# A change to a kernel

A Trainium2 kernel in raw Bass. Each change is traced through the code before it is run; then its result is given, and at the end why.

## The inputs

From the reference program:

~~~python
kernel_name = 'mk_seq_preln_d1_jaxref_r4_775e1c'
~~~

The reference program's inputs, by name, type and shape:

~~~text
L0_attn_x: float32 [16, 512, 256]
L0_attn_alpha: float32 []
L0_attn_Wq: float32 [256, 256]
L0_attn_bq: float32 [256]
L0_attn_Wk: float32 [256, 256]
L0_attn_bk: float32 [256]
L0_attn_Wv: float32 [256, 256]
L0_attn_bv: float32 [256]
L0_attn_W_o: float32 [16, 16, 16]
L0_attn_Wfc: float32 [256, 256]
L0_attn_bfc: float32 [256]
L0_ffn_W1: float32 [8, 256, 512]
L0_ffn_b1: float32 [8, 512]
L0_ffn_W3: float32 [8, 256, 512]
L0_ffn_b3: float32 [8, 512]
L0_ffn_W2: float32 [8, 512, 256]
L0_ffn_b2: float32 [8, 256]
L0_ffn_Wg: float32 [256, 8]
L0_ffn_bg: float32 [8]
L0_ffn_Wf: float32 [256, 256]
L0_ffn_bf: float32 [256]
~~~

## The kernel

This version passes the check below. Parts that the changes do not touch are left out, as marked.

~~~python
import numpy as np
import concourse.bass as bass
from concourse import mybir
from contextlib import ExitStack
F32 = mybir.dt.float32
F16 = mybir.dt.float16
BF16 = mybir.dt.bfloat16
I32 = mybir.dt.int32
U32 = mybir.dt.uint32
U16 = mybir.dt.uint16
ALU = mybir.AluOpType
ACT = mybir.ActivationFunctionType
AX = mybir.AxisListType
P = 128
B, S, D, H, HD = 16, 512, 256, 16, 16
MAX_W, MIN_W = 120, 24
HALF_MAX = MAX_W // 2
NT = S // P
NC = D // P
PAIRS = H // 2
Q = 64
NK = S // Q
ROUNDS = 2 * NK
# ... lines 24 to 27 left out
NE, HID, TOPK = 8, 512, 2
# ... lines 29 to 33 left out
META = 8
M_TOKEN, M_GATES, M_FIRST = 0, 2, 6
ROW = 2 * D + META
# ... lines 37 to 47 left out
N_MATS, MAT = 3, NC * HID
# ... lines 49 to 52 left out
def exists(b):
    return 0 <= b < B
def wait(eng, sem, value):
    if value <= 0:
        return
    eng.wait_ge(sem, value)
def wait_on_tick(nc, pool, tick, column, sem, value):
    if isinstance(value, int) and value <= 0:
        return
    pool.wait_ge(sem, value)
    nc.gpsimd.tensor_tensor(tick[:, column:column + 1], tick[:, NB:NB + 1], tick[:, NB:NB + 1], ALU.add)
LEAD_BATCHES = 2
FIRST_STEP, LAST_STEP = -1, B + 2
JOB_SLOTS = {0: ("V", 1, 0), 1: ("V", 1, 1), 2: ("T", 3, 0), 3: ("T", 3, 1), 4: ("D", -1, 0), 5: ("D", -1, 1), 6: ("QK", 3, 0),
             7: ("R", -2, 0), 9: ("QK", 3, 1), 10: ("G", -1, 0), 11: ("G", -1, 1), 12: ("QK", 3, 2), 13: ("M", 1, 0),
             14: ("G", -1, 2), 15: ("QK", 3, 3)}
def shared_bank_jobs():
# ... lines 70 to 73 left out
    for i in range(FIRST_STEP, LAST_STEP + 1):
        for n in sorted(JOB_SLOTS):
            stage, ahead, k = JOB_SLOTS[n]
# ... lines 77 to 97 left out
def loaded_expert(i):
    return (i + 1) // 2 if i % 2 and 0 <= (i + 1) // 2 < NE else None
def split_expert(i):
    return i // 2 if i % 2 == 0 and 0 <= i // 2 < NE else None
def stored_expert(i):
    return (i - 1) // 2 if i % 2 and 0 <= (i - 1) // 2 < NE else None
# ... lines 104 to 107 left out
def build_setup(nc, io, keep):
    with ExitStack() as ctx:
        def sb(name, shape, dt=F32):
            return ctx.enter_context(nc.sbuf_tensor(name, shape, dt))
        def sem(name):
            return ctx.enter_context(nc.semaphore(name))
# ... lines 114 to 142 left out
        s_w2 = [sem(f"s_w2in{p}") for p in range(2)]
        s_w2f = [sem(f"s_w2fst{p}") for p in range(2)]
        s_b2c = sem("s_b2c")
        s_b2, s_b2a, s_b2p, s_id, s_wt, s_wtc, s_wf, s_wfc, s_wcc, s_bias = (
            sem(n) for n in ("s_b2", "s_b2a", "s_b2p", "s_id", "s_wt", "s_wtc", "s_wfp", "s_wfc", "s_wcc", "s_bias"))
        s_ld, s_wo, s_wz, s_mag, s_all, s_iota, s_exp, s_exped, s_wc, s_flu = (
            sem(n) for n in ("s_ld", "s_wo", "s_wz", "s_mag", "s_all", "s_iota", "s_exp", "s_exped", "s_wc", "s_flu"))
# ... lines 150 to 152 left out
        def _(sp):
# ... lines 154 to 163 left out
            for n, dst in (("bfc", keep["bfc_row"]), ("bf", keep["bf_row"])):
                sp.dma_start(dst[:], io[n].rearrange("(a n) -> a n", a=1).to_broadcast([P, D])).then_inc(s_ld, 16)
            sp.dma_start(keep["bg_row"][:], io["bg"].rearrange("(a n) -> a n", a=1).to_broadcast([P, 8])).then_inc(s_ld, 16)
            sp.dma_start(keep["wg"][:], io["Wg"].rearrange("(c p) n -> p c n", p=P)).then_inc(s_ld, 16)
            sp.dma_start(last2[:], io["x"][:, S - 2:S, :]).then_inc(s_ld, 16)
            sp.dma_start(alpha[:], io["alpha"].to_broadcast([P, 1])).then_inc(s_ld, 16)
            for k in range(2):
                sp.dma_start(first2[:, k:k + 1], io["x"][0:1, S - 2 + k, 0:1].to_broadcast([P, 1])).then_inc(s_ld, 16)
# ... lines 172 to 182 left out
        def _(pool):
# ... lines 184 to 207 left out
            nc.gpsimd.partition_all_reduce(fluct_all[:], fluct[:], P, bass.bass_isa.ReduceOp.add).then_inc(s_all, 1)
        @block.scalar
        def _(act):
# ... lines 211 to 217 left out
            def copy_transposed(e):
                act.wait_ge(s_wt, e + 1)
                nc.scalar.activation(w2_t[e % 2][:], p_w2t[:, e % 2], ACT.Copy).then_inc(s_wtc, 1)
# ... lines 221 to 223 left out
            for e in range(NE):
# ... lines 225 to 229 left out
                nc.scalar.activation(w2f[e % 2][:], p_w2f[:, e % 2], ACT.Copy).then_inc(s_wfc, 1)
# ... lines 231 to 279 left out
        def _(dve):
# ... lines 281 to 287 left out
            nc.vector.memset(keep["fill_rows"][:, :, 2 * D:2 * D + 2].bitcast(I32), NOWHERE)
            dve.wait_ge(s_b2, 48)
            nc.vector.tensor_copy(b2_all[:], b2_t[:, :, :, None].to_broadcast([P, NC, NE, P])).then_inc(s_b2a, 1)
            for p in range(2):
                nc.vector.memset(keep["v"][p][:], 1.0)
            nc.vector.memset(keep["ks"][0][:], M_SCALE)
            dve.wait_ge(s_ld, LOADS)
            dve.drain()
            for k, n in enumerate(("q", "k", "v")):
                nc.vector.tensor_reduce(out=mag[:, k:k + 1], in_=w_in[n][:], axis=AX.XY, op=ALU.max, apply_absolute_value=True)
            for k in range(2):
                last = nc.vector.tensor_reduce(out=mag[:, M_BQ + k:M_BQ + k + 1], in_=b_cols[:, NC * k:NC * k + NC],
                                               axis=AX.X, op=ALU.max, apply_absolute_value=True)
            for k in range(2):
                last = nc.vector.tensor_reduce(out=mag[:, M_EB + NE * k:M_EB + NE * k + NE], in_=keep["b13"][:, k], axis=AX.X, op=ALU.max,
# ... lines 303 to 306 left out
            nc.vector.tensor_tensor(last2[:, 0, :], last2[:, 1, :], last2[:, 0, :], ALU.subtract)
            nc.vector.tensor_copy(sg[:, 0:1], alpha[:])
            nc.vector.tensor_tensor(first2[:, 0:1], first2[:, 1:2], first2[:, 0:1], ALU.subtract)
            dve.drain()
            nc.vector.tensor_reduce(out=fluct[0:B, :], in_=last2[:, 0, :], axis=AX.X, op=ALU.add,
                                    apply_absolute_value=True).then_inc(s_flu, 1)
            nc.vector.tensor_reduce(out=first2[:, 1:2], in_=first2[:, 0:1], axis=AX.X, op=ALU.max,
# ... lines 314 to 317 left out
            nc.vector.tensor_scalar(dist[Q:P, :], dist[Q:P, :], float(Q), None, ALU.add)
            nc.vector.tensor_copy(bv_wide[:], bv_cols[:, :, None].to_broadcast([P, NC, P]))
# ... lines 320 to 325 left out
            nc.vector.tensor_scalar(sg[:, 2:3], sg[:, 1:2], 1.0, None, ALU.add)
# ... lines 327 to 329 left out
            nc.vector.tensor_scalar(sg[:, 3:4], fluct_all[:], 1.0 / (B * D), None, ALU.mult)
            dve.drain()
            nc.vector.tensor_tensor(sg[:, 3:4], sg[:, 3:4], first2[:, 1:2], ALU.subtract)
            dve.drain()
            nc.vector.scalar_tensor_tensor(sg[:, 4:5], sg[:, 3:4], sg[:, 2:3], first2[:, 1:2], ALU.mult, ALU.add).then_inc(s_exp, 1)
# ... lines 335 to 337 left out
            for k in range(2):
                nc.vector.scalar_tensor_tensor(mag_all[:, M_BQ + k:M_BQ + k + 1], mag_all[:, M_WQ + k:M_WQ + k + 1], float(D),
                                               mag_all[:, M_BQ + k:M_BQ + k + 1], ALU.mult, ALU.add)
# ... lines 341 to 357 left out
            nc.vector.scalar_tensor_tensor(keep["unscale"][:, 3:4], mag_pow[:, M_BQ:M_BQ + 1], 1.0 / float(np.sqrt(HD)),
                                           mag_pow[:, M_BK:M_BK + 1], ALU.mult, ALU.mult)
            for k, n in enumerate(("q", "k", "v")):
                nc.vector.tensor_scalar(keep[f"w{n}_hi"][:], w_in[n][:], mag_inv[:, k:k + 1], None, ALU.mult)
            dve.drain()
            for k, n in enumerate(("q", "k", "v")):
                nc.vector.scalar_tensor_tensor(keep[f"w{n}_lo"][:], w_in[n][:], mag_inv[:, k:k + 1], keep[f"w{n}_hi"][:],
                                               ALU.mult, ALU.subtract)
            dve.wait_ge(s_exped, 2)
            nc.vector.tensor_scalar(sg[:, 6:7], sg[:, 5:6], 1.0, None, ALU.add)
# ... lines 368 to 370 left out
            nc.vector.tensor_scalar(sg[:, 7:8], sg[:, 6:7], float(MAX_W - MIN_W), float(MIN_W), ALU.mult, ALU.add)
# ... lines 372 to 376 left out
            nc.vector.tensor_tensor(keep["bfc_row"][:], p_w2t[:, 1, 1, 0:D], keep["bfc_row"][:], ALU.add)
            dve.drain()
def build_attention(nc, io, keep):
    with ExitStack() as ctx:
        def sb(name, shape, dt=F32):
            return ctx.enter_context(nc.sbuf_tensor(name, shape, dt))
        def pb(name, shape, dt=F32):
            return ctx.enter_context(nc.psum_tensor(name, shape, dt))
        def sem(name):
            return ctx.enter_context(nc.semaphore(name))
        xt = [sb(f"xt{p}", [P, NT, D]) for p in range(2)]
        xn = sb("xn", [P, NT, D])
# ... lines 389 to 395 stand in the diff
        qk_hi = sb("qk_hi", [P, 4, S], F16)
        qk_lo = sb("qk_lo", [P, 4, S], F16)
        probs = [sb(f"probs{p}", [P, 4, WIN]) for p in range(3)]
        out_t = sb("out_t", [P, 2, S])
        att_t = sb("att_t", [P, S])
# ... lines 401 to 403 left out
        m_rows = sb("m_rows", [Q, P], F16)
# ... lines 405 to 409 left out
        mv2 = sb("mv2", [P, NT, 2])
        rs2, var2 = sb("rs2", [P, NT]), sb("var2", [P, NT])
        lg, ge, gates = sb("lg", [P, NT, NE]), sb("ge", [P, NT, NE]), sb("gates", [P, NT, NE])
        gm, gs = sb("gm", [P, NT]), sb("gs", [P, NT])
        gw = [sb(f"gw{j}", [P, NT]) for j in range(TOPK)]
# ... lines 415 to 421 stand in the diff
        unscale = keep["unscale"]
        cnt_i, cnt_f = sb("cnt_i", [P, NE], I32), sb("cnt_f", [P, NE])
        first_f, fill_f = sb("first_f", [P, NE + 1]), sb("fill_f", [P, NE])
        mags, w_pow = sb("mags", [P, NE, N_MATS]), sb("w_pow", [P, NE, N_MATS])
        bound = sb("bound", [P, 2, NE])
        s_tab, s_mags, s_fill = sem("s_tab"), sem("s_mags"), sem("s_fill_first")
        w_mat = sb("w_mat", [P, N_MATS, MAT])
        w_hi, w_lo = sb("w_hi", [P, N_MATS, MAT], F16), sb("w_lo", [P, N_MATS, MAT], F16)
        w_sum = sb("w_sum", [P, N_MATS])
        w_mag, w_all, w_inv = sb("w_mag", [P, N_MATS]), sb("w_all", [P, N_MATS]), sb("w_inv", [P, N_MATS])
        w_rows = sb("w_rows", [P, P, N_MATS])
        s_magw, s_magr, s_wsum = sem("s_magw"), sem("s_magr"), sem("s_wsum")
        s_wld, s_wmag, s_wall, s_winv, s_whi, s_wlo, s_wst = (
            sem(n) for n in ("s_wld", "s_wmag", "s_wall", "s_winv", "s_whi", "s_wlo", "s_wst"))
# ... lines 436 to 438 left out
        p_sh = pb("p_sh", [P, 2, 512])
        mag_dram = nc.dram_tensor("mag_dram", [NE, P, N_MATS], F32, kind="Internal").ap()
        qk_dram = nc.dram_tensor("qk_dram", [2, 2, NC, 2, 3, Q, S], F16, kind="Internal").ap()
        s_x = [sem(f"s_x{p}") for p in range(2)]
        s_xres = sem("s_xres")
        s_stage = [sem(f"s_stage{w}") for w in range(2)]
        s_stack = [[sem(f"s_stack{gk}{p}") for p in range(2)] for gk in range(2)]
        s_mrow = sem("s_mrow")
        s_x2st, s_scat = sem("s_x2st"), sem("s_scat")
        s_lg, s_ge, s_ch, s_xo = sem("s_lg"), sem("s_ge"), sem("s_ch"), sem("s_xo")
        s_mv1, s_rs1, s_xn = sem("s_mv1"), sem("s_rs1"), sem("s_xn")
        s_mv2, s_rs2, s_x2n = sem("s_mv2"), sem("s_rs2"), sem("s_x2n")
        s_full = [sem(f"s_full{p}") for p in range(2)]
        s_free = [sem(f"s_free{p}") for p in range(2)]
        s_xh, s_qk = sem("s_xh"), sem("s_qk")
        s_sc, s_mx = sem("s_sc"), sem("s_mx")
        s_st, s_pr, s_pv = sem("s_st"), sem("s_pr"), sem("s_pv")
        s_placed = sem("s_placed")
        s_att, s_res, s_hi2, s_lo2 = sem("s_att"), sem("s_res"), sem("s_hi2"), sem("s_lo2")
        s_taken = sem("s_taken")
        block = ctx.enter_context(nc.Block())
        STACK_DMAS, STAGE_DMAS = 4, 6
        MROW_DMAS = 4
        HALF = PAIRS // 2
# ... lines 463 to 468 stand in the diff
            def load_residual(b):
                taken(sp, s_free, "D", b - 1, 1)
                sp.dma_start(x_res[:], io["x"][b].rearrange("(t p) d -> p t d", p=P)).then_inc(s_xres, 16)
            def stage(b, w):
                sp.wait_ge(s_qk, 4 * b + 2 * w + 2)
                for term, src in enumerate(((qk_hi, qk_lo, qk_hi), (qk_hi, qk_hi, qk_lo))[w]):
# ... lines 475 to 493 stand in the diff
                    p0 = Q * e + 3 * HD
                    for half in range(2):
                        sp.dma_start(qs[b % 2][p0:p0 + 1, HALF * half:HALF * half + HALF, :].rearrange("a g (k q) -> a (g k) q", q=Q),
                                     m_rows[Q // 2 * e:Q // 2 * e + Q // 2, Q * half:Q * half + Q]).then_inc(s_mrow, 16)
            def store(b):
                sp.wait_ge(s_xo, b + 1)
                sp.dma_start(io["out"][b].rearrange("(t p) d -> p t d", p=P), x2[:]).then_inc(s_x2st, 16)
            load_x(0)
            load_x(1)
            for b in range(LEAD_BATCHES):
                stage(b, 0)
# ... lines 505 to 530 stand in the diff
                        sp.dma_start(keep["w_first"][part][:], io["w_split"][0, part].rearrange("p (k c) -> p k c", k=N_MATS)).then_inc(s_mags, 16)
                    sp.dma_start(mags[:], io["w_mags"].rearrange("e p k -> p e k")).then_inc(s_mags, 16)
            sp.wait_ge(s_tab, 1)
            fill(nc, sp, io, keep, 0, s_fill)
            sp.wait_ge(s_x2st, 16 * B)
            sp.wait_ge(s_fill, 16)
        @block.gpsimd
        def _(pool):
            def rstd(var, rs):
                return nc.gpsimd.tensor_tensor(rs[:], var[:], keep["neg_half"][:], ALU.pow)
            def norm(b):
                pool.wait_ge(s_mv1, b + 1)
                wait(pool, s_xn, b)
                rstd(var1, rs1)
                pool.drain()
                nc.gpsimd.tensor_tensor(shift1[:], less1[:], rs1[:], ALU.mult).then_inc(s_rs1, 1)
            def split_qk(b, k):
                taken(pool, s_free, "QK", b, k)
# ... lines 549 to 555 stand in the diff
                nc.gpsimd.tensor_copy(words[:, :, M_TOKEN:M_TOKEN + 2].bitcast(I32)[:, :, 0], keep["token"][:])
                nc.gpsimd.tensor_copy(gate_words[:, :, 0], gw[0][:])
                nc.gpsimd.tensor_copy(gate_words[:, :, 1], gw[1][:])
                nc.gpsimd.tensor_copy(words[:, :, M_FIRST:M_FIRST + 2].bitcast(F32)[:, :, 0], first[0][:])
                pool.drain()
                for t in range(1, NT):
                    nc.gpsimd.tensor_tensor(runs[:, t + 1, :], runs[:, t, :], ranks[:, 1, t, :], ALU.add)
                    pool.drain()
                nc.gpsimd.tensor_tensor(pos[:], ranks[:, 0], runs[:, 0:NT, :], ALU.add)
                pool.drain()
                nc.gpsimd.tensor_copy(runs[:, 0, :], runs[:, NT, :])
                nc.gpsimd.tensor_tensor(pos[:], pos[:], keep["region_row"][:, None, :].to_broadcast([P, NT, NE]), ALU.add)
                nc.gpsimd.tensor_scalar(keep["token"][:], keep["token"][:], float(S), 0.0, ALU.add, ALU.add)
                pool.drain()
                for j in range(TOPK):
                    nc.gpsimd.tensor_tensor(pick2[:], one[j][:], pos[:], ALU.mult)
                    pool.drain()
                    for half in (4, 2):
                        nc.gpsimd.tensor_tensor(pick2[:, :, 0:half], pick2[:, :, 0:half], pick2[:, :, half:2 * half], ALU.add)
# ... lines 575 to 596 stand in the diff
            def second_norm(b):
                pool.wait_ge(s_mv2, b + 1)
# ... lines 599 to 605 stand in the diff
                    split_qk(b, k)
            norm(2)
            for i in STEPS:
                if exists(i + 2) and i > FIRST_STEP:
# ... lines 610 to 623 stand in the diff
                    second_norm(i - 1)
                if exists(i - 2):
                    place(i - 2)
                if exists(i):
# ... lines 628 to 639 stand in the diff
            def norm(b):
                act.wait_ge(s_rs1, b + 1)
                filled(act, s_full, "T", b - 1, 1)
                for t in range(NT):
                    last = nc.scalar.activation(xn[:, t, :], xt[b % 2][:, t, :], ACT.Identity, bias=shift1[:, t:t + 1], scale=rs1[:, t:t + 1])
                last.then_inc(s_xn, 1)
            def transposed_hi(b, c):
# ... lines 647 to 650 left out
                nc.scalar.activation(xh[b % 2][:, c, :], p_sh[:, bank, :], ACT.Copy).then_inc(s_xh, 1)
            def scaled_qk(b, k):
                bank, _, full = job("QK", b, k)
                wait(act, s_qk, 4 * b + k - 3)
                wait(act, s_stage[k // 2], 16 * STAGE_DMAS * b)
# ... lines 656 to 660 left out
            def scaled_values(b, k):
                if k == 0:
                    wait(act, s_pv, ROUNDS * (b - 2))
                bank, _, full = job("V", b, k)
                act.wait_ge(s_full[bank], full)
                nc.scalar.activation(v[b % 3][:, 4 * k:4 * k + 4, :, 0:HD].rearrange("p j u d -> p (j u) d"),
                                     p_sh[:, bank, :].rearrange("p (n d) -> p n d", d=HD), ACT.Copy, scale=unscale[:, 2:3]).then_inc(s_free[bank], 1)
            def exps(b, n):
                r = ROUNDS * b + n
                lo, hi, _ = window(n % NK)
                act.wait_ge(s_st, r + 1)
                wait(act, s_pv, r - 2)
# ... lines 673 to 675 left out
            def maxima(b):
                bank, _, full = job("M", b, 0)
                act.wait_ge(s_full[bank], full)
                wait(act, s_mrow, 16 * MROW_DMAS * b)
                nc.scalar.activation(m_rows[:], p_sh[0:Q, bank, 0:P], ACT.Copy, scale=-1.0 / M_SCALE).then_inc(s_free[bank], 1)
            def gate_operand(b, c):
                bank, _, full = job("G", b, c)
                act.wait_ge(s_full[bank], full)
# ... lines 684 to 691 stand in the diff
                if k < 2:
                    act.dma_start(w_mat[:, k, :].rearrange("p (c h) -> p c h", c=NC),
                                  io[("W1", "W3")[k]][e].rearrange("(c p) h -> p c h", p=P)).then_inc(s_wld, 16)
                else:
                    act.dma_start(w_mat[:, k, :], io["w2f"][e]).then_inc(s_wld, 16)
            def spread_magnitudes(e, k):
# ... lines 698 to 700 left out
                else:
                    act.wait_ge(s_magw, 16 * e + 16)
                    wait(act, s_wsum, e)
                    act.dma_start(w_rows[:], mag_dram[e].rearrange("(a q) k -> a q k", a=1).to_broadcast([P, P, N_MATS])).then_inc(s_magr, 16)
            def squares(e, k):
                if k == 0:
                    act.wait_ge(s_wld, 48 * e + 48)
                    wait(act, s_wst, 48 * e)
                nc.scalar.activation(w_hi[:, k, :], w_mat[:, k, :], ACT.Square, accum_out=w_mag[:, k:k + 1]).then_inc(s_wmag, 1)
            def scaled_weights(e, k):
# ... lines 711 to 713 left out
                nc.scalar.activation(w_mat[:, k, :], w_mat[:, k, :], ACT.Copy, scale=w_inv[:, k:k + 1])
                act.drain()
                nc.scalar.activation(w_hi[:, k, :], w_mat[:, k, :], ACT.Copy).then_inc(s_whi, 1)
            def copy_ranks(b):
                bank, _, full = job("R", b, 0)
                act.wait_ge(s_full[bank], full)
                wait(act, s_placed, b)
                nc.scalar.activation(ranks[:].rearrange("p a t e -> p (a t e)"), p_sh[:, bank, 0:2 * NT * NE], ACT.Copy).then_inc(s_free[bank], 1)
# ... lines 722 to 724 left out
            for b in range(LEAD_BATCHES):
                norm(b)
# ... lines 727 to 730 left out
            for i in STEPS:
                for n in range(ROUNDS):
                    if exists(i):
                        exps(i, n)
                    if exists(i + 3) and n == 0:
                        norm(i + 3)
                    if exists(i + 1):
# ... lines 738 to 741 left out
                    if exists(i + 3):
# ... lines 743 to 746 left out
                    if exists(i - 2):
                        if n == 1:
                            gate_exp(i - 2)
                        if n == 7:
                            copy_ranks(i - 2)
                    if exists(i - 1):
                        if n in (10, 11):
                            gate_operand(i - 1, n - 10)
# ... lines 755 to 763 stand in the diff
                        if n in (0, 2):
                            spread_magnitudes(split_expert(i), n // 2)
                        if n in (10, 13, 14):
                            scaled_weights(split_expert(i), (10, 13, 14).index(n))
        @block.vector
        def _(dve):
            def over_experts(x):
                return x[:, :, None].to_broadcast([P, NT, NE])
# ... lines 772 to 774 left out
            def stats(st, mv, var, s_mv):
# ... lines 776 to 779 left out
                nc.vector.tensor_scalar(var[:], mv[:, :, 1], EPS, X_SCALE ** -2, ALU.add, ALU.mult).then_inc(s_mv, 1)
            def normalise(dst, x, mv, rs):
                for t in range(NT):
                    last = nc.vector.tensor_scalar(dst[:, t, :], x[:, t, :], mv[:, t, 0:1], rs[:, t:t + 1], ALU.subtract, ALU.mult)
                return last
            def first_stats(b):
# ... lines 786 to 789 left out
                wait(dve, s_rs1, b)
                nc.vector.tensor_scalar(less1[:], mv1[:, :, 0], -1.0, None, ALU.mult)
                nc.vector.tensor_scalar(var1[:], mv1[:, :, 1], EPS, X_SCALE ** -2, ALU.add, ALU.mult).then_inc(s_mv1, 1)
# ... lines 793 to 795 left out
            def transposed_lo(b, c):
                bank, _, _ = job("T", b, c)
                dve.wait_ge(s_xh, 2 * b + c + 1)
                nc.vector.tensor_tensor(xl[b % 2][:, c, :], p_sh[:, bank, :], xh[b % 2][:, c, :],
                                        ALU.subtract).then_inc(s_free[bank], 1)
            def magnitudes(e):
                dve.wait_ge(s_magr, 16 * e + 16)
                nc.vector.tensor_reduce(out=w_sum[:], in_=w_rows[:].rearrange("p q k -> p k q"), axis=AX.X, op=ALU.max).then_inc(s_wsum, 1)
            def weight_scales(e):
                dve.wait_ge(s_wall, e + 1)
                nc.vector.tensor_scalar(w_inv[:], w_all[:], W_TINY, None, ALU.max)
# ... lines 807 to 812 left out
            def row_max(r):
                b, gk, k = r // ROUNDS, r % ROUNDS // NK, r % NK
                lo, hi, _ = window(k)
                if r % ROUNDS == 0:
                    filled(dve, s_full, "M", b - 2, 0)
                dve.wait_ge(s_sc, r + 1)
                maxes = mx[:, b % 2, 0:Q].rearrange("p (e s k) -> p e s k", e=2, k=NK)[:, :, 2 * gk:2 * gk + 2, k]
                nc.vector.tensor_reduce(out=maxes, in_=p_max[:, :, 0:2 * WIN].rearrange("p e (s w) -> p e s w", s=2)[:, :, :, 0:hi - lo],
                                        axis=AX.X, op=ALU.max).then_inc(s_mx, 1)
            def take_out(b, gk):
                if gk == 0:
                    filled(dve, s_full, "D", b - 1, 1)
                dve.wait_ge(s_pv, ROUNDS * b + NK * gk + NK)
                for half in range(2):
                    nc.vector.transpose(out_t[:, half, :], p_out[:, half, :]).then_inc(s_taken, 1)
            def divide(b, gk):
                dve.drain()
                blocks = out_t[:].rearrange("p h (c r) -> p h c r", r=32)
                nc.vector.reciprocal(sums[:], blocks[:, :, :, HD])
                dve.drain()
                nc.vector.tensor_tensor(att_t[:].rearrange("p (c h d) -> p h c d", h=2, d=HD), blocks[:, :, :, 0:HD],
                                        sums[:, :, :, None].to_broadcast([P, 2, S // 32, HD]), ALU.mult)
                dve.drain()
                nc.vector.transpose(att[:, gk, :], att_t[:]).then_inc(s_att, 1)
            def residual(b, k):
                if k == 0:
                    dve.wait_ge(s_res, b + 1)
                    wait(dve, s_x2st, 16 * b)
                bank, _, full = job("D", b, k)
                dve.wait_ge(s_full[bank], full)
                nc.vector.tensor_tensor(x2[:, 2 * k:2 * k + 2, :], p_sh[:, bank, :].rearrange("p (t d) -> p t d", t=2),
                                        x_res[:, 2 * k:2 * k + 2, :], ALU.add).then_inc(s_free[bank], 1)
            def second_norm(b):
                dve.wait_ge(s_rs2, b + 1)
# ... lines 847 to 852 stand in the diff
                nc.vector.scalar_tensor_tensor(lg[:], p_sh[:, bank, 0:NT * NE].rearrange("p (t e) -> p t e", t=NT), 1.0 / X_SCALE,
                                               keep["bg_row"][:, None, :].to_broadcast([P, NT, NE]), ALU.mult, ALU.add).then_inc(s_free[bank], 1)
                dve.drain()
                nc.vector.tensor_reduce(out=gm[:], in_=lg[:], axis=AX.X, op=ALU.max)
                dve.drain()
                nc.vector.tensor_tensor(lg[:], lg[:], over_experts(gm), ALU.subtract).then_inc(s_lg, 1)
            def softmax_gates(b):
                dve.wait_ge(s_ge, b + 1)
                nc.vector.tensor_reduce(out=gs[:], in_=ge[:], axis=AX.X, op=ALU.add)
# ... lines 862 to 865 left out
            def choose(b, j):
                dve.drain()
                if j == 0:
                    wait(dve, s_placed, b)
                nc.vector.tensor_reduce(out=gw[j][:], in_=gates[:], axis=AX.X, op=ALU.max)
# ... lines 871 to 873 left out
                nc.vector.tensor_tensor(pick[:], one[j][:], keep["expert_row"][:, None, :].to_broadcast([P, NT, NE]), ALU.mult)
                dve.drain()
                nc.vector.tensor_reduce(out=first[j][:], in_=pick[:], axis=AX.X, op=ALU.max)
# ... lines 877 to 879 left out
                if j == 0:
                    nc.vector.scalar_tensor_tensor(gates[:], one[0][:], -2.0, gates[:], ALU.mult, ALU.add)
                else:
                    nc.vector.tensor_tensor(chosen[:], one[0][:], one[1][:], ALU.add).then_inc(s_ch, 1)
            def expert_tables():
                dve.wait_ge(s_placed, B)
                table = keep["table"]
                counts = keep["runs"][:, 0, :]
                nc.vector.tensor_scalar(cnt_i[:], counts, float(FT - 1), None, ALU.add)
                nc.vector.memset(first_f[:], 0.0)
                nc.vector.scalar_tensor_tensor(fill_f[:], keep["expert_row"][:], float(REGION), counts, ALU.mult, ALU.add)
                dve.drain()
                nc.vector.tensor_scalar(cnt_i[:], cnt_i[:], FT.bit_length() - 1, None, ALU.logical_shift_right)
                nc.vector.tensor_scalar(table[:, T_FILL, :], fill_f[:], -float(REGION), None, ALU.add)
# ... lines 894 to 897 left out
                for e in range(NE):
                    nc.vector.tensor_tensor(first_f[:, e + 1:e + 2], first_f[:, e:e + 1], cnt_f[:, e:e + 1], ALU.add)
                    dve.drain()
                nc.vector.tensor_copy(table[:, T_FIRST, :], first_f[:, 0:NE]).then_inc(s_tab, 1)
            def expert_scales():
# ... lines 903 to 906 left out
                for k in range(2):
                    nc.vector.scalar_tensor_tensor(bound[:, k, :], mags[:, :, k], BOUND, keep["b_mag"][:, k, :], ALU.mult, ALU.add)
# ... lines 909 to 928 left out
            for i in STEPS:
                for n in range(ROUNDS):
                    r = max_round(i, n)
                    if r is not None:
                        row_max(r)
                    if exists(i + 3):
                        if n in (3, 4):
                            transposed_lo(i + 3, n - 3)
                    if exists(i - 2):
# ... lines 938 to 941 left out
                    if exists(i - 1):
# ... lines 943 to 948 left out
                        if n == 7:
                            dve.drain()
                            part_stats(x2, st2, range(NT))
                            stats(st2, mv2, var2, s_mv2)
                    if exists(i):
                        if n == 9:
                            take_out(i, 0)
                        if n == 10:
                            divide(i, 0)
# ... lines 958 to 963 stand in the diff
                        if n == 5:
                            magnitudes(split_expert(i))
                        if n == 8:
                            weight_scales(split_expert(i))
                    if exists(i + 4):
# ... lines 969 to 976 left out
        def _(pe):
            def shared(stage, b, k):
                bank, free, _ = job(stage, b, k)
                wait(pe, s_free[bank], free)
                return bank
            def transposes(stage, b, c, src, ready):
                bank = shared(stage, b, c)
                if c == 0:
                    pe.wait_ge(ready, b + 1)
                for t in range(NT):
                    last = nc.tensor.transpose(p_sh[:, bank, P * t:P * t + P], src[:, t, P * c:P * c + P], keep["ident"][:])
                last.then_inc(s_full[bank], 1)
            def project(b, k):
# ... lines 990 to 995 left out
                for j, (w, x) in enumerate(terms):
# ... lines 997 to 1000 left out
            def values(b, k):
                terms = [(xh, keep["wv_hi"]), (xh, keep["wv_lo"]), (xl, keep["wv_hi"])]
                bank = shared("V", b, k)
                for j in range(4):
                    q0 = Q * (4 * k + j)
                    for term, (x, w) in enumerate(terms):
                        for c in range(NC):
                            for half in range(2):
                                last = nc.tensor.matmul(p_sh[Q * half:Q * half + Q, bank, P * j:P * j + P], x[b % 2][:, c, q0:q0 + Q],
                                                        w[:, c, P * half:P * half + P], start=(term == 0 and c == 0),
                                                        stop=(term == 2 and c == NC - 1), tile_position=(0, Q * half), skip_group_check=True)
                last.then_inc(s_full[bank], 1)
            def masked_scores(scores, n, left, right, depth):
                gk, k = n // NK, n % NK
                lo, hi, off = window(k)
                for e in range(2):
                    for half in range(2):
                        out = scores[Q * half:Q * half + Q, e, 0:2 * WIN].rearrange("p (s w) -> p s w", s=2)[:, :, 0:hi - lo]
                        nc.tensor.matmul(out, keep["ident_bf"][Q * e:Q * e + Q, Q * e:Q * e + Q],
                                         keep["mask"][Q * e:Q * e + Q, None, off:off + hi - lo].to_broadcast([Q, 2, hi - lo]), start=True,
                                         stop=False, tile_position=(Q * e, Q * half), skip_group_check=True)
                for s in range(2):
                    for e in range(2):
                        for half in range(2):
                            pr, rows_of = HALF * half + 2 * gk + s, slice(Q * e, Q * e + depth)
                            last = nc.tensor.matmul(scores[Q * half:Q * half + Q, e, WIN * s:WIN * s + hi - lo],
                                                    left[rows_of, pr, Q * k:Q * k + Q], right[rows_of, pr, lo:hi], start=False, stop=True,
                                                    tile_position=(Q * e, Q * half), skip_group_check=True)
                return last
            def score_for_max(r):
                b, n = r // ROUNDS, r % ROUNDS
                if n % NK == 0:
                    pe.wait_ge(s_stack[n // NK][b % 2], 16 * STACK_DMAS * (b // 2 + 1))
                wait(pe, s_mx, r)
                masked_scores(p_max, n, qs[b % 2], ks[b % 2], 3 * HD).then_inc(s_sc, 1)
            def score_for_exp(b, n):
                if n == 0:
                    pe.wait_ge(s_mrow, 16 * MROW_DMAS * (b + 1))
                wait(pe, s_pr, ROUNDS * b + n)
                masked_scores(p_exp, n, ks[b % 2], qs[b % 2], 3 * HD + 1).then_inc(s_st, 1)
            def weigh_values(r):
                b, gk, k = r // ROUNDS, r % ROUNDS // NK, r % NK
                lo, hi, _ = window(k)
                if r % ROUNDS == 0:
                    for j in range(2):
                        taken(pe, s_free, "V", b, j)
                if k == 0:
                    wait(pe, s_taken, 2 * (2 * b + gk))
                pe.wait_ge(s_pr, r + 1)
                for g in range(4):
                    for half in range(2):
                        rows_of = slice(Q * half, Q * half + Q)
                        last = nc.tensor.matmul(p_out[32 * g:32 * g + 32, half, lo:hi], v[b % 3][rows_of, k, 4 * gk + g, :],
                                                probs[r % 3][rows_of, g, 0:hi - lo], start=(k == 0), stop=(k == NK - 1),
                                                tile_position=(Q * half, 32 * g), skip_group_check=True)
                last.then_inc(s_pv, 1)
            def transpose_max(b):
                bank = shared("M", b, 0)
                pe.wait_ge(s_mx, ROUNDS * b + ROUNDS)
# ... lines 1060 to 1091 left out
            for i in STEPS:
                for n in range(ROUNDS):
                    r = max_round(i, n)
                    if r is not None:
                        score_for_max(r)
                    if exists(i):
                        score_for_exp(i, n)
                    r = value_round(i, n)
                    if r is not None:
                        weigh_values(r)
                    if exists(i + 1):
# ... lines 1103 to 1121 left out
    def sb(name, shape, dt=F32):
        return ctx.enter_context(nc.sbuf_tensor(name, shape, dt))
    keep = {"ident": sb("ident", [P, P]), "ident_h": sb("ident_h", [P, P], F16), "bf_row": sb("bf_row", [P, D]),
            "runs": sb("runs", [P, NT + 1, NE]), "expert_row": sb("expert_row", [P, NE]), "tick": sb("tick", [P, NB + 1])}
    return keep
def build_attention_kept(nc, ctx, keep):
    def sb(name, shape, dt=F32):
        return ctx.enter_context(nc.sbuf_tensor(name, shape, dt))
# ... lines 1130 to 1146 left out
    keep["qs"] = [sb(f"qs{p}", [P, PAIRS, S], F16) for p in range(2)]
    keep["ks"] = [sb(f"ks{p}", [P, PAIRS, S], F16) for p in range(2)]
    keep["v"] = [sb(f"v{p}", [P, NK, H // 2, 2 * HD]) for p in range(3)]
    keep["mx"] = sb("mx", [P, 2, P])
def build_experts(nc, io, kept):
    with ExitStack() as ctx:
        def sb(name, shape, dt=F32):
            return ctx.enter_context(nc.sbuf_tensor(name, shape, dt))
        def pb(name, shape, dt=F32):
            return ctx.enter_context(nc.psum_tensor(name, shape, dt))
        def sem(name):
            return ctx.enter_context(nc.semaphore(name))
# ... lines 1159 to 1174 left out
        s_w = [sem(f"s_w{e}") for e in range(NE)]
        s_fill, s_rows, s_t, s_tc, s_meta = sem("s_fill"), sem("s_rows"), sem("s_t"), sem("s_tc"), sem("s_meta")
        s_h, s_t1, s_t3, s_p, s_silu, s_hi, s_lo = (sem(n) for n in ("s_h13", "s_t1", "s_t3", "s_prod", "s_silu", "s_hhi", "s_hlo"))
        s_y, s_yb, s_yw, s_sc = sem("s_y"), sem("s_yb"), sem("s_yw"), sem("s_ysc")
        s_next = sem("s_next")
# ... lines 1180 to 1188 left out
        def _(sp):
            def weights(e):
                for part in range(2):
                    sp.dma_start(w[e][part][:], io["w_split"][e, part].rearrange("p (k c) -> p k c", k=N_MATS)).then_inc(s_w[e], 16)
# ... lines 1193 to 1259 left out
        def _(act):
            def copy_parts(g):
                act.wait_ge(s_t, g + 1)
                act.wait_ge(s_h, 4 * g)
                for c in range(NC):
                    nc.scalar.activation(xt[0][:, c, :], p_t[:, 0, c, :], ACT.Copy).then_inc(s_tc, 1)
            copy_parts(0)
            def body(e, j, g):
                for m in range(KC + 1):
# ... lines 1269 to 1273 left out
                    if m >= 1:
# ... lines 1275 to 1280 left out
                        nc.scalar.activation(h[0][:, k, :], hf[k % 2][:], ACT.Copy, scale=kept["h_scale"][:, e:e + 1]).then_inc(s_hi, 1)
                copy_parts(g + 1)
                act.wait_ge(s_sc, 64 * g)
                for b in range(NB):
                    if b % 2 == 0:
                        act.wait_ge(s_yb, 2 * g + b // 2 + 1)
                    nc.scalar.activation(yw[:, b, :], y[:, b, :], ACT.Copy, scale=gate[:, b:b + 1]).then_inc(s_yw, 1)
            tiles(act, body)
        @block.vector
        def _(dve):
# ... lines 1291 to 1295 left out
            def next_words():
                dve.drain()
                nc.vector.tensor_copy(meta_next[:], tile_rows[:, :, 2 * D:ROW]).then_inc(s_next, 1)
# ... lines 1299 to 1310 left out
            def split(e, g, k):
                dve.wait_ge(s_hi, 4 * g + (k + 1))
                nc.vector.scalar_tensor_tensor(h[1][:, k, :], hf[k % 2][:], kept["h_scale"][:, e:e + 1], h[0][:, k, :],
                                               ALU.mult, ALU.subtract).then_inc(s_lo, 1)
            def body(e, j, g):
                for m in range(KC):
                    dve.wait_ge(s_h, 4 * g + (m + 1))
                    dve.wait_ge(s_silu, 4 * g + max(m - 1, 0))
                    nc.vector.tensor_scalar(t3[m % 2][:], p_h[:, m % 2, 1, :], kept["undo13"][:, 1, e:e + 1], kept["b13"][:, 1, e, m:m + 1],
                                            ALU.mult, ALU.add).then_inc(s_t3, 1)
# ... lines 1321 to 1331 left out
                for k in range(2):
                    nc.vector.scalar_tensor_tensor(y[:, 2 * k:2 * k + 2, :], p_y[:, k], kept["undo2"][:, e:e + 1],
                                                   kept["b2_rows"][:, e, None, :].to_broadcast([P, 2, D]), ALU.mult, ALU.add).then_inc(s_yb, 1)
            tiles(dve, body)
        @block.gpsimd
        def _(pool):
            def body(e, j, g):
                pool.drain()
                pool.wait_ge(s_meta, g + 1)
                for b in range(NB):
                    wait_on_tick(nc, pool, kept["tick"], b, s_yw, 4 * g + (b + 1))
                    nc.gpsimd.indirect_dma_start(out=io["out"].rearrange("b s d -> (b s) d"), out_offset=bass.IndirectOffsetOnAxis(
                        ap=meta[:, b, M_TOKEN:M_TOKEN + 2].bitcast(I32), axis=0), in_=yw[:, b, :], in_offset=None,
                        bounds_check=TOKENS - 1, oob_is_err=False, compute_op=ALU.add).then_inc(s_sc, 16)
# ... lines 1346 to 1350 left out
    def sb(name, shape, dt=F32):
        return ctx.enter_context(nc.sbuf_tensor(name, shape, dt))
# ... lines 1353 to 1361 left out
def build_program(nc, io):
    io = dict(io)
    io["routed"] = nc.dram_tensor("routed", [NE * REGION, ROW], U16, kind="Internal").ap()
    io["w2f"] = nc.dram_tensor("w2f_scratch", [NE, P, MAT], F32, kind="Internal").ap()
    io["w_split"] = nc.dram_tensor("w_split", [NE, 2, P, N_MATS * MAT], F16, kind="Internal").ap()
    io["w_mags"] = nc.dram_tensor("w_mags", [NE, P, N_MATS], F32, kind="Internal").ap()
# ... lines 1368 to 1379 left out
def kernel(**inputs):
# ... lines 1381 to 1385 left out
    arrays, io = {}, {}
    for name, given in _INS.items():
# ... lines 1388 to 1399 left out
        io[name] = nc.dram_tensor(f"in_{name}", a.shape, _mybir.dt.from_np(a.dtype), kind="ExternalInput").ap()
    io["out"] = nc.dram_tensor("out_0", [B, S, D], _mybir.dt.float32, kind="ExternalOutput").ap()
# ... lines 1402 to 1404 left out
~~~

## The check

Each version is built for the chip and then run in the instruction-level simulator with its race detector on. The run must end, and the outputs must be finite and agree with the reference within bounds. A version can fail by a data race, a semaphore race, a deadlock, NaN or inf, wrong values, a read of memory that it has not written, or a refusal by the build. The simulator fills memory that was never written with NaN and refuses most reads of bytes that still belong to an earlier tile.

## Change 1, to the kernel above

~~~diff
--- before.py
+++ after.py
@@ -389,7 +389,7 @@
         x_res = sb("x_res", [P, NT, D])
         x2 = sb("x2_sb", [P, NT, D])
         x2n = sb("x2n", [P, NT, D])
-        rows = [sb(f"rows{p}", [P, NT, ROW], F16) for p in range(2)]
+        rows = [sb(f"rows{p}", [P, NT, ROW], F16) for p in range(3)]
         xh = [sb(f"xh{p}", [P, NC, S], F16) for p in range(2)]
         xl = [sb(f"xl{p}", [P, NC, S], F16) for p in range(2)]
         qf = sb("qf", [P, 4, S])
@@ -415,7 +415,7 @@
         one = [sb(f"one{j}", [P, NT, NE]) for j in range(TOPK)]
         pick, pick2, pos = sb("pick", [P, NT, NE]), sb("pick2", [P, NT, NE]), sb("pos", [P, NT, NE])
         chosen = sb("chosen", [P, NT, NE], BF16)
-        slots = [sb(f"slots{p}", [P, TOPK, NT], I32) for p in range(2)]
+        slots = [sb(f"slots{p}", [P, TOPK, NT], I32) for p in range(3)]
         slot = sb("slot", [P, NT])
         ranks, first = sb("ranks", [P, 2, NT, NE]), [sb(f"first{j}", [P, NT]) for j in range(TOPK)]
         qs, ks, v, mx = keep["qs"], keep["ks"], keep["v"], keep["mx"]
@@ -463,6 +463,9 @@
         STEPS = range(FIRST_STEP, LAST_STEP + 1)
         @block.sync
         def _(sp):
+            def after_round(i, n):
+                if exists(i):
+                    sp.wait_ge(s_st, ROUNDS * i + n + 1)
             def load_x(b):
                 wait(sp, s_xn, b - 1)
                 sp.dma_start(xt[b % 2][:], io["x"][b].rearrange("(t p) d -> p t d", p=P)).then_inc(s_x[b % 2], 16)
@@ -475,19 +478,21 @@
                     for e in range(2):
                         sp.dma_start(qk_dram[b % 2, w, :, e, term].rearrange("g p s -> p g s"),
                                      src[Q * e:Q * e + Q, 2 * w:2 * w + 2, :]).then_inc(s_stage[w], 16)
-            def stack(b, gk):
+            def stack(b, gk, w):
+                dst = (qs, ks)[w][b % 2]
                 wait(sp, s_st, ROUNDS * (b - 2) + NK * gk + NK)
-                for w, dst in enumerate((qs, ks)):
-                    sp.wait_ge(s_stage[w], 16 * STAGE_DMAS * (b + 1))
-                    for e in range(2):
-                        src = qk_dram[b % 2, w, gk, e].rearrange("r (d h s) t -> (r d) h (s t)", d=HD, h=2)
-                        sp.dma_start(dst[b % 2][Q * e:Q * e + 3 * HD, :, :].rearrange("p (h g s) t -> p g h (s t)", h=2, g=2)[:, gk],
-                                     src).then_inc(s_stack[gk][b % 2], 16)
-            def store_weights(e):
+                sp.wait_ge(s_stage[w], 16 * STAGE_DMAS * (b + 1))
+                for e in range(2):
+                    src = qk_dram[b % 2, w, gk, e].rearrange("r (d h s) t -> (r d) h (s t)", d=HD, h=2)
+                    sp.dma_start(dst[Q * e:Q * e + 3 * HD, :, :].rearrange("p (h g s) t -> p g h (s t)", h=2, g=2)[:, gk],
+                                 src).then_inc(s_stack[gk][b % 2], 16)
+            def store_high_weights(e):
+                sp.wait_ge(s_whi, 3 * e + 3)
+                sp.dma_start(io["w_split"][e, 0], w_hi[:].rearrange("p k c -> p (k c)")).then_inc(s_wst, 16)
+                sp.dma_start(io["w_mags"][e], w_all[:]).then_inc(s_wst, 16)
+            def store_low_weights(e):
                 sp.wait_ge(s_wlo, 3 * e + 3)
-                for part, src in enumerate((w_hi, w_lo)):
-                    sp.dma_start(io["w_split"][e, part], src[:].rearrange("p k c -> p (k c)")).then_inc(s_wst, 16)
-                sp.dma_start(io["w_mags"][e], w_all[:]).then_inc(s_wst, 16)
+                sp.dma_start(io["w_split"][e, 1], w_lo[:].rearrange("p k c -> p (k c)")).then_inc(s_wst, 16)
             def store_max(b):
                 taken(sp, s_free, "M", b, 0)
                 for e in range(2):
@@ -505,26 +510,34 @@
                 load_x(b + 2)
                 stage(b, 1)
                 for gk in range(2):
-                    stack(b, gk)
+                    for w in range(2):
+                        stack(b, gk, w)
             for i in STEPS:
-                if exists(i + 4) and i > FIRST_STEP:
-                    load_x(i + 4)
+                if 2 <= i + 1 < B:
+                    stack(i + 1, 1, 0)
+                    after_round(i, 1)
+                    stack(i + 1, 1, 1)
+                if stored_expert(i) is not None:
+                    store_high_weights(stored_expert(i))
                 if exists(i + 2) and i > FIRST_STEP:
+                    after_round(i, 2)
                     stage(i + 2, 1)
+                if exists(i + 5):
+                    after_round(i, 4)
+                    load_x(i + 5)
                 if exists(i):
                     load_residual(i)
                 if stored_expert(i) is not None:
-                    store_weights(stored_expert(i))
+                    store_low_weights(stored_expert(i))
                 if exists(i + 2) and i > FIRST_STEP:
-                    stack(i + 2, 0)
+                    for w in range(2):
+                        stack(i + 2, 0, w)
+                if exists(i + 3):
+                    stage(i + 3, 0)
                 if exists(i + 1):
                     store_max(i + 1)
-                if exists(i + 3):
-                    stage(i + 3, 0)
                 if exists(i - 1):
                     store(i - 1)
-                if exists(i + 2) and i > FIRST_STEP:
-                    stack(i + 2, 1)
                 if i == B - 1:
                     sp.wait_ge(s_wst, 48 * NE)
                     for part in range(2):
@@ -549,7 +562,7 @@
                 nc.gpsimd.tensor_tensor(qk_lo[:, k, :], qf[:, k, :], qk_hi[:, k, :], ALU.subtract).then_inc(s_qk, 1)
             def place(b):
                 runs = keep["runs"]
-                words = rows[b % 2][:, :, 2 * D:ROW]
+                words = rows[b % 3][:, :, 2 * D:ROW]
                 gate_words = words[:, :, M_GATES:M_GATES + 4].bitcast(F32)
                 taken(pool, s_free, "R", b, 0)
                 nc.gpsimd.tensor_tensor(runs[:, 1, :], runs[:, 0, :], ranks[:, 1, 0, :], ALU.add)
@@ -575,22 +588,19 @@
                         pool.drain()
                     nc.gpsimd.tensor_tensor(slot[:], pick2[:, :, 0], pick2[:, :, 1], ALU.add)
                     pool.drain()
-                    last = nc.gpsimd.tensor_copy(slots[b % 2][:, j, :], slot[:])
+                    last = nc.gpsimd.tensor_copy(slots[b % 3][:, j, :], slot[:])
                 last.then_inc(s_placed, 1)
                 pool.drain()
             def scatter(b, j):
                 for t in range(NT):
                     nc.gpsimd.indirect_dma_start(out=io["routed"], out_offset=bass.IndirectOffsetOnAxis(
-                        ap=slots[b % 2][:, j, t:t + 1], axis=0), in_=rows[b % 2][:, t, :].bitcast(U16), in_offset=None).then_inc(s_scat, 16)
+                        ap=slots[b % 3][:, j, t:t + 1], axis=0), in_=rows[b % 3][:, t, :].bitcast(U16), in_offset=None).then_inc(s_scat, 16)
             def all_magnitudes(e):
                 pool.wait_ge(s_wsum, e + 1)
                 nc.gpsimd.tensor_tensor(w_all[:], w_sum[:], keep["half"][:], ALU.pow).then_inc(s_wall, 1)
             def low_weights(e, k):
                 pool.wait_ge(s_whi, 3 * e + k + 1)
                 nc.gpsimd.tensor_tensor(w_lo[:, k, :], w_mat[:, k, :], w_hi[:, k, :], ALU.subtract).then_inc(s_wlo, 1)
-            def residual_out(b):
-                pool.wait_ge(s_x2n, b + 1)
-                nc.gpsimd.tensor_tensor(x2[:], x2[:], keep["bf_row"][:, None, :].to_broadcast([P, NT, D]), ALU.add).then_inc(s_xo, 1)
             def residual_bias(b):
                 pool.wait_ge(s_xres, 16 * b + 16)
                 nc.gpsimd.tensor_tensor(x_res[:], x_res[:], keep["bfc_row"][:, None, :].to_broadcast([P, NT, D]), ALU.add).then_inc(s_res, 1)
@@ -599,7 +609,7 @@
                 rstd(var2, rs2).then_inc(s_rs2, 1)
             def low_rows(b):
                 pool.wait_ge(s_hi2, b + 1)
-                nc.gpsimd.tensor_tensor(rows[b % 2][:, :, D:2 * D], x2n[:], rows[b % 2][:, :, 0:D], ALU.subtract).then_inc(s_lo2, 1)
+                nc.gpsimd.tensor_tensor(rows[b % 3][:, :, D:2 * D], x2n[:], rows[b % 3][:, :, 0:D], ALU.subtract).then_inc(s_lo2, 1)
             for b in range(LEAD_BATCHES):
                 norm(b)
                 for k in range(4):
@@ -610,14 +620,12 @@
                     split_qk(i + 2, 3)
                 if exists(i - 2):
                     low_rows(i - 2)
-                if exists(i - 3):
-                    scatter(i - 3, 0)
-                    scatter(i - 3, 1)
                 if split_expert(i) is not None:
                     all_magnitudes(split_expert(i))
                 if stored_expert(i) is not None:
-                    for k in range(N_MATS):
-                        low_weights(stored_expert(i), k)
+                    low_weights(stored_expert(i), 2)
+                if exists(i - 3):
+                    scatter(i - 3, 0)
                 if exists(i + 3):
                     split_qk(i + 3, 0)
                 if exists(i - 1):
@@ -628,12 +636,15 @@
                     residual_bias(i)
                 if exists(i + 3):
                     split_qk(i + 3, 1)
-                if exists(i - 1):
-                    residual_out(i - 1)
+                if exists(i + 4):
+                    norm(i + 4)
                 if exists(i + 3):
                     split_qk(i + 3, 2)
-                if exists(i + 4):
-                    norm(i + 4)
+                if exists(i - 3):
+                    scatter(i - 3, 1)
+                if split_expert(i) is not None:
+                    low_weights(split_expert(i), 0)
+                    low_weights(split_expert(i), 1)
             pool.wait_ge(s_scat, 16 * TOPK * NT * B)
         @block.scalar
         def _(act):
@@ -684,8 +695,8 @@
                 nc.scalar.activation(xt2[:, c, :], p_sh[:, bank, :], ACT.Copy).then_inc(s_free[bank], 1)
             def high_rows(b):
                 act.wait_ge(s_x2n, b + 1)
-                wait(act, s_scat, 128 * (b - 1))
-                nc.scalar.activation(rows[b % 2][:, :, 0:D], x2n[:], ACT.Copy).then_inc(s_hi2, 1)
+                wait(act, s_scat, 128 * (b - 2))
+                nc.scalar.activation(rows[b % 3][:, :, 0:D], x2n[:], ACT.Copy).then_inc(s_hi2, 1)
             def load_weights(e, k):
                 if k == 0:
                     wait(act, s_wlo, 3 * e)
@@ -755,9 +766,8 @@
                         if n == 11:
                             high_rows(i - 1)
                     if loaded_expert(i) is not None:
-                        if n == 9:
-                            for k in range(N_MATS):
-                                load_weights(loaded_expert(i), k)
+                        if n in (8, 9, 10):
+                            load_weights(loaded_expert(i), n - 8)
                         if n in (13, 14, 15):
                             squares(loaded_expert(i), n - 13)
                     if split_expert(i) is not None:
@@ -847,6 +857,8 @@
                 filled(dve, s_full, "G", b - 1, 1)
                 wait(dve, s_lo2, b)
                 normalise(x2n, x2, mv2, rs2).then_inc(s_x2n, 1)
+            def residual_out(b):
+                nc.vector.tensor_tensor(x2[:], x2[:], keep["bf_row"][:, None, :].to_broadcast([P, NT, D]), ALU.add).then_inc(s_xo, 1)
             def logits(b):
                 bank, _, full = job("G", b, 2)
                 dve.wait_ge(s_full[bank], full)
@@ -958,6 +970,8 @@
                     if exists(i - 1):
                         if n == 9:
                             second_norm(i - 1)
+                        if n == 11:
+                            residual_out(i - 1)
                         if n == 15:
                             logits(i - 1)
                     if split_expert(i) is not None:
~~~

### Trace

1. Hunks, in order.
 - `rows` and `slots` go from 2 to 3 buffers: +4*520*2 = 4160 B and +2*4*4 = 32 B per partition.
 - SP gains `after_round` on `s_st`. `stack` is split by `w` (`qs`, `ks`, `s_stack`). `store_weights` is split into high (`s_whi`) and low (`s_wlo`), both on `s_wst`.
 - SP loop: `stack(.,1,.)` moves to the start of the next step, `load_x` runs one step earlier, `stage(i+3,0)` moves before `store_max`.
 - Pool: `rows`/`slots` are indexed `b % 3`; `residual_out` is removed; `scatter(.,1)`, `norm` and `low_weights` move.
 - ACT: `high_rows` waits for `s_scat` at `128 * (b - 2)`; `load_weights` is spread over rounds 8 to 10.
 - DVE: `residual_out` is added at round 11.

2. Space. The growth is 4192 B per partition. The tensor list has gaps, so no total can be formed.

3. Stack counts. Does `s_stack` still reach 64 per batch? Each `stack(b,gk,w)` issues two DMAs, so two calls give 4*16 = 64, matching `16 * STACK_DMAS * (b // 2 + 1)`. The prologue makes both calls for batches 0 and 1. The loop gives gk 0 to batch i+2 from i = 0, and gk 1 to batch i+1 from i = 1. Each batch from 2 to 15 gets each half once. Overwriting `qs`/`ks` stays behind `wait(sp, s_st, ROUNDS * (b - 2) + NK * gk + NK)`.

4. Could `after_round(i, 1)` before `stack(i+1,1,1)` deadlock? It needs `score_for_exp(i,1)`. On PE that sits behind `score_for_max` of the same rounds. `max_round` is left out. The M job for batch i+1 is in slot 13 of step i, and `transpose_max` needs all 16 maxima, so the lead is at least about two rounds; a lead of 2 to 4 puts gk 1 at rounds 4 to 6. Only a lead of 7 or more would block, and no printed line shows that.

5. `qk_dram` reuse. `stage(i+3,0)` overwrites the half read by `stack(i+1,gk,0)`. It waits `s_qk` at 4(i+3)+2, so after `split_qk(i+3,1)`, which follows the QK job of slot 9. With the lead of step 4, PE has by then waited for the full `s_stack[1]` of batch i+1. For `stage(i+2,1)`, `after_round(i,2)` follows score rounds of batch i, whose maxima waited on both stacks. On `s_stage[0]`, `stack(i+1,1,0)` asks 96(i+2) after `stage(i+2,0)` has gone out, but `stack(i+1,0,0)` on the same SP queue met that value earlier.

6. `load_x`. The prologue loads 0 to 3; i = -1 loads 4, the last is i = 10 loading 15. `load_x(4)` waits `s_xn >= 3`, given by `norm(2)` on ACT at step -1, round 0. That norm follows `s_rs1`, which follows the statistics of x[2], so `xt[0]` and `s_x[0]` are free.

7. Weights. `store_high_weights(e)` adds 32 and the low store 16, so `s_wst` is still 48 per expert, and `squares(e+1,0)` waits for all of it. Pool issues `low_weights(e,0)` and `(e,1)` at the end of the split step, behind `s_whi` from rounds 10 and 13, and `(e,2)` in the stored step. `load_weights(e+1,0)` waits `s_wlo` 3(e+1); the other two follow on ACT. No ACT round up to 13 of the split step is seen to need the pool work queued behind.

8. `residual_out` on DVE. It follows `second_norm` (the reader of `x2`) on the same engine, and `divide` drains at round 10 while i exists. Both operands are F32 in SBUF with one shape after broadcast. `store(i-1)` still waits `s_xo`, one per batch. The next write of `x2` waits for `s_x2st`.

9. `norm(i+4)` moved ahead of `split_qk(i+3,2)`. It needs `first_stats(i+4)` in step i, whose load went out in step i-1. No printed DVE line before it waits for the pool work now queued behind, so no cycle is visible.

10. Rows ring. `high_rows(b)` writes `rows[b % 3]`, last read by `scatter(b-3, .)`. Total increments for batches 0 to b-3 are 8*16*(b-2) = 128(b-2), so the constant is arithmetically right. Can other increments supply it?

11. For b = 3, ACT is in step 4, round 11, waiting `s_scat >= 128`. Pool issued `scatter(0,0)` and `scatter(0,1)` in step 3, the second near its end. In step 4 pool issues `scatter(1,0)` (64 more) before `second_norm(3)`. That gives `s_rs2`, then DVE `second_norm(3)` gives `s_x2n = 4`, which `high_rows(3)` waits for first. So `scatter(1,0)` is always issued before this wait is passed. Up to 192 increments can have been issued, and 128 can be made of `scatter(0,0)`, `scatter(1,0)` and none of `scatter(0,1)`.

12. Does anything finish `scatter(0,1)` before `scatter(1,0)` goes out? `scatter` has no wait. Between them stand `split_qk(5,3)`, `low_rows(2)` (waits `s_hi2`) and the weight lines. `high_rows(2)` waits `128 * 0`, which `wait` skips. No `pool.drain()` call stands between `scatter(0,1)` and `scatter(1,0)`. The Trainium skill's page "DMA: Bandwidth & Descriptors" says that two in-flight DMAs sharing a semaphore can satisfy a count early, and nothing orders DMAs across the 16 engines. Queue order therefore does not close it.

13. The earlier arrangement, for contrast: `high_rows(b)` asked 128(b-1), and `scatter(b-1,.)` came after `low_rows(b)`, which waits for `high_rows(b)`. No later increments could be in flight. The third buffer with the relaxed count removed that separation. A middle trip, b = 8, repeats it: 768 wanted, `scatter(6,0)` already out. The last, b = 15, wants 1664 with `scatter(13,0)` out.

14. Consequence. ACT may overwrite `rows[0]` while `scatter(0,1)` still reads it. The root is the ambiguous wait on `s_scat`, so a semaphore race is the natural first report; a data race on `rows` is its shadow. In time the DMAs would normally be done by then, so wrong values are unlikely.

15. Weighing. Stacks, loads, weights and the DVE addition close on printed lines. The `s_scat` wait of `high_rows(3)` is open on every schedule, because `scatter(1,0)` always precedes it. The forecast is a semaphore race. The remaining doubt is whether the detector treats one gpsimd queue's completions as ordered.

Verdict before the run: it fails with a semaphore race (chance of passing: 32 in 100).

### Result

The version failed with a semaphore race.

~~~text
SemaphoreRace: Activation (I-3198) waits for semaphore $149 s_scat >= 128, which can be met by Pool (I-1452) (incremented it to 80), Pool (I-1455) (incremented it to 96), Pool (I-1458) (incremented it to 112), Pool (I-1461) (incremented it to 128) and also by Pool (I-1470) (incremented it to 144), Pool (I-1473) (incremented it to 160), Pool (I-1476) (incremented it to 176), Pool (I-1479) (incremented it to 192): on hardware the wait may pass after either.
~~~

## Trying a fix

Step 11 found this fault. The Activation wait for 128 is `high_rows(3)`; the increments to 80 through 128 are `scatter(0, 1)`, those to 144 through 192 `scatter(1, 0)`. The repair gives each `rows` buffer its own semaphore, keeping the third buffer's slack.

~~~diff
--- before.py
+++ after.py
@@ -445,5 +445,5 @@
         s_stack = [[sem(f"s_stack{gk}{p}") for p in range(2)] for gk in range(2)]
         s_mrow = sem("s_mrow")
-        s_x2st, s_scat = sem("s_x2st"), sem("s_scat")
+        s_x2st, s_scat = sem("s_x2st"), [sem(f"s_scat{p}") for p in range(3)]
         s_lg, s_ge, s_ch, s_xo = sem("s_lg"), sem("s_ge"), sem("s_ch"), sem("s_xo")
         s_mv1, s_rs1, s_xn = sem("s_mv1"), sem("s_rs1"), sem("s_xn")
@@ -595,5 +595,5 @@
                 for t in range(NT):
                     nc.gpsimd.indirect_dma_start(out=io["routed"], out_offset=bass.IndirectOffsetOnAxis(
-                        ap=slots[b % 3][:, j, t:t + 1], axis=0), in_=rows[b % 3][:, t, :].bitcast(U16), in_offset=None).then_inc(s_scat, 16)
+                        ap=slots[b % 3][:, j, t:t + 1], axis=0), in_=rows[b % 3][:, t, :].bitcast(U16), in_offset=None).then_inc(s_scat[b % 3], 16)
             def all_magnitudes(e):
                 pool.wait_ge(s_wsum, e + 1)
@@ -646,5 +646,6 @@
                     low_weights(split_expert(i), 0)
                     low_weights(split_expert(i), 1)
-            pool.wait_ge(s_scat, 16 * TOPK * NT * B)
+            for p in range(3):
+                pool.wait_ge(s_scat[p], 16 * TOPK * NT * ((B + 2 - p) // 3))
         @block.scalar
         def _(act):
@@ -696,5 +697,5 @@
             def high_rows(b):
                 act.wait_ge(s_x2n, b + 1)
-                wait(act, s_scat, 128 * (b - 2))
+                wait(act, s_scat[b % 3], 128 * (b // 3))
                 nc.scalar.activation(rows[b % 3][:, :, 0:D], x2n[:], ACT.Copy).then_inc(s_hi2, 1)
             def load_weights(e, k):
~~~

Before `high_rows(b)` its semaphore carries exactly the `b // 3` earlier batches of that buffer. `scatter(b, j)` follows `low_rows(b)`, which needs `s_hi2` from `high_rows(b)`, so no uncounted increment precedes the wait. The final counts are 768, 640 and 640, all 2048 increments. Two more semaphores are needed, and a left-out use of `s_scat` or a second fault in the moved queue work could still fail; both look unlikely. Chance of passing: 86 in 100.

The patched version failed with a data race.

~~~text
RaceCondition: Single-core race (core 0)
WRITE(x2_sb) without proper synchronization with prior op READ(x2_sb) which is DVE instruction #1234, but this WRITE is only synchronized with DVE instructions through #1233.
Prior Instruction I-6547 : DVE TensorScalarPtr wait:S[s_lo2]>=15 out=[dt.float32@x2n_set:[[1024, 128], [1, 256]]] in=[dt.float32@x2_sb_set:[[1024, 128], [1, 256]], dt.float32@mv2_set:[[8, 128], [1, 1]], dt.float32@rs2_set:[[4, 128], [1, 1]]] op0=AluOpType.subtract reverse0=False op1=AluOpType.mult reverse1=False apply_transpose=False is_tensor_scalar_addr=False is_scalar_tensor_tensor=False is_tensor_tensor_scan=False negate_second_output=False 
[cut]
~~~

### A second try, on top of the first

The run no longer reports the semaphore race: the first fault is gone, and one it hid now shows. The named read is an instruction of `normalise(x2n, x2, ...)` on DVE. Its wait for `s_lo2` at 15 makes it batch 15, in step 16, round 9. The write is cut from the message, but it fits the moved `residual_out(15)` at round 11, synchronised only through #1233 while the read is #1234. Up to step 15, `divide(i, 0)` drains at round 10; in step 16 `exists(i)` is false, so that drain is missing. Step 8 noted the condition but leaned on engine order. On Pool, `s_x2n` had ordered the write. The repair must finish the reads before the write in every step, so `residual_out` needs its own `dve.drain()`.

~~~diff
--- before.py
+++ after.py
@@ -860,4 +860,5 @@
                 normalise(x2n, x2, mv2, rs2).then_inc(s_x2n, 1)
             def residual_out(b):
+                dve.drain()
                 nc.vector.tensor_tensor(x2[:], x2[:], keep["bf_row"][:, None, :].to_broadcast([P, NT, D]), ALU.add).then_inc(s_xo, 1)
             def logits(b):
~~~

The drain follows all four `normalise` reads and precedes the write of `x2` in every step, batch 15 included. It waits only for earlier DVE work, so it adds no cycle, count or space. `store` still waits for `s_xo`, and the next `residual` for `s_x2st`. The remaining risk is a later fault in the tail steps or in the expert phase; the moved Pool, Activation and SP lines show none. Chance of passing: 90 in 100.

The patched version passed the check.

The second run confirms both repairs in the simulator; the patched version was not run on a chip. Together they cure the races. The first forecast called a second fault unlikely; `x2_sb` was one. The third buffer and its slack stay. `dve.drain()` also holds `residual_out` behind other DVE work in steps up to 15. A drain in step 16 alone, after round 9 and before round 11, would also do.

## Why change 1 failed

The rule stands in the message and in the Trainium skill's page "DMA: Bandwidth & Descriptors": DMAs in flight on one semaphore can fill a count early, and nothing orders DMAs across engines. Before the change the count was `128 * (b - 1)`, and `scatter(b-1, .)` stood behind `low_rows(b)`, hence behind `high_rows(b)`.

A chip could be harmed: ACT could overwrite `rows[0]` while `scatter(0,1)` still reads it. Not run; how often is unknown.

The second fault has its own rule. The check does not take program order on DVE as proof that an earlier read has finished before a later write of the same bytes; here a drain or a semaphore must show it. Before the change the write was on Pool, behind `s_x2n`. That a chip would be harmed by this write after a read is not shown.

The trace in hindsight. The forecast was right. Steps 10 to 12 decided it: the constant fits the arithmetic, but increments of `scatter(1,0)` can stand in for missing ones of `scatter(0,1)`.

Step 12 is false in one operand: "`split_qk(5,3)`" should be `split_qk(6,3)`, since step 4 runs `split_qk(i + 2, 3)`. The conclusion stands.

Step 8 wrote "while i exists" and did not follow batch 15 into step 16, so step 15 was wrong to count the DVE addition as closed.

Step 4 rested on the left-out `max_round` and a guessed lead, and step 5 borrowed it. Step 15 was therefore also wrong to say that the stacks close on printed lines. The patched version passed with the same stack order, so no deadlock arose there in the simulator. Step 14's "unlikely" was a guess about timing.

The result settles step 15's doubt for this wait: the detector does not treat the increments of `s_scat` by `scatter(0,1)` and `scatter(1,0)`, on one Pool queue, as ordered. The data race on `rows` named as a shadow falls with the same repair; the one on `x2_sb` is separate.

To carry over. When a deeper buffer ring lets a wait ask for an older DMA total, list the later increments of that semaphore that are ordered neither after the wait nor after the increments it counts; if there are any, a correct total does not show that the older DMAs finished. When an instruction moves to another engine, check its ordering in the last steps too, where a neighbour's drain may no longer run.
